# A change to a kernel

A Trainium2 kernel in raw Bass. Each change is traced through the code before it is run; then its result is given, and at the end why.

## The inputs

From the reference program:

~~~python
kernel_name = 'mk_vit_tower_d1_tok_img512_r4_8607b3'
~~~

The reference program's inputs, by name, type and shape:

~~~text
x: float32 [128, 3, 64, 64]
L0_tok_w: float32 [128, 768]
L0_tok_b: float32 [128]
L0_attn_qkv_w: float32 [384, 128]
L0_attn_proj_w: float32 [128, 128]
L0_attn_proj_b: float32 [128]
L0_ffn_router_w: float32 [128, 8]
L0_ffn_router_b: float32 [8]
L0_ffn_Wi: float32 [8, 128, 512]
L0_ffn_Wh: float32 [8, 128, 512]
L0_ffn_b: float32 [8, 512]
L0_ffn_Wo: float32 [8, 128, 128]
L0_ffn_bo: float32 [8, 128]
~~~

## The kernel

This version passes the check below. Parts that the changes do not touch are left out, as marked.

~~~python
from contextlib import ExitStack
import concourse.bass as bass
from concourse import mybir
ALU = mybir.AluOpType
ACT = mybir.ActivationFunctionType
AX_X = mybir.AxisListType.X
F32 = mybir.dt.float32
F16 = mybir.dt.float16
I32 = mybir.dt.int32
P = 128
IMAGES = 128
PATCHES = 16
TOKENS = IMAGES * PATCHES
KCH = 6
HEADS, DH = 8, 16
EXPERTS, TOPK = 8, 2
GATES = 4 * P
ROW_TILES = 4
SUPER = ROW_TILES * P
NSUPER = TOKENS // SUPER
TILES = NSUPER * ROW_TILES
STREAMS = 2
ROUNDS = NSUPER // STREAMS
LN_EPS = 1e-5
RSQRT_GUESS = float(0x5F3759DF)
NEWTON = 3
BIG = 3.0e38
TINY = 2.0 ** -100
W_TOP = 1024.0
EXPONENT = 0x7F800000
TWICE_BIAS = float(254 << 23)
IN_HI, IN_LO, HID_HI, HID_LO = range(4)
SEQ = EXPERTS * TOPK * PATCHES
HALF = SEQ // 2
UNROLL = P // PATCHES
BODIES = IMAGES // UNROLL
C_IDENT = 0
C_BAND = 128
C_OWN = 160
C_RANK = 166
C_COLS = 174
def vit_moe_lstm_kernel(nc, patches, tok_w, tok_b, qkv_w, proj_w, proj_b, router_w, router_b,
                        w_in, w_hid, gate_b, w_out, out_b, consts, out):
    with ExitStack() as ctx:
        def sb(name, shape, dt=F32):
            return ctx.enter_context(nc.sbuf_tensor(name, shape, dt))
        def sem(name):
            return ctx.enter_context(nc.semaphore(name))
        quads = [ctx.enter_context(nc.psum_tensor(f"quad{z}", [P, 4, 512], F32)) for z in range(2)]
        gate_bank = [[quads[0][:, 2 * g + par, :] for par in range(2)] for g in range(2)]
        turned = [quads[1][:, g, 0:P] for g in range(2)]
        yT_bank, y_bank = (quads[1][:, 2 + n, 0:P] for n in range(2))
        cst = sb("cst", [P, C_COLS])
# ... lines 54 to 77 left out
        B = []
# ... lines 79 to 97 left out
        xm = sb("xm", [P, 2, 2, SEQ], F16)
        h16 = sb("h16", [P, 2, 2, SEQ], F16)
        hs = sb("hs", [P, 2, SEQ])
        gt = work[:, 0:12 * P].rearrange("p (g n) -> p g n", g=2)
# ... lines 102 to 108 left out
        scr_c = nc.dram_tensor("scr_c", [IMAGES, 16, PATCHES], F32).ap()
        scr_m = nc.dram_tensor("scr_m", [IMAGES, 16, PATCHES], F16).ap()
        names = """const_in w_small_in w_out_in stage_in stage_free diff_ready top_ready top_done prep_done w_ready
            xT_ready zeroed xm_ready ones_ready passed dve_done tok_w_in routed gap_ready gexp_ready ck_ready yT_psum yT_ready y_psum y_ready y_out""".split()
        S = {n: sem(n) for n in names}
        names = """patches_in patches_first embedded hT_ready h1_tr h1_ready xn_ready xn_tr xnT_ready qkv_ready q_copied v_copied
            kx_ready scores_ready split_ready shifted exp_ready p_ready ax_ready axT_ready heads_ready oT_ready proj_ready h2_ready
            xn2_ready xn2_tr xn2T_ready xT_hi xT_lo router_ready ck_tr ckT_ready
            gates_ready ifg_ready o_ready c_ready thc_ready state_ready tr_ready h_ready hid_ready low_ready hc_done mixed m_in c_in prod_ready
            scr_stored""".split()
        pair = {n: [sem(f"{n}{z}") for z in range(2)] for n in names}
# ... lines 120 to 123 left out
        def _(sp):
            def load_patches(z, i):
                tokens = bass.ds((i * STREAMS + z) * SUPER, SUPER)
                for chunks, arrived in ((slice(0, KCH // 2), "patches_first"), (slice(KCH // 2, KCH), "patches_in")):
                    sp.dma_start(B[z]["pt"][:, chunks, :], patches_v[:, chunks, tokens]
                                 ).then_inc(pair[arrived][z], 16)
# ... lines 130 to 139 left out
            def load_expert(e):
                for dst, src in ((stage[1:P, 0, :], w_in[bass.ds(e, 1), 1:P, :]),
                                 (stage[0:1, 0, :], gate_b[bass.ds(e, 1), :].unsqueeze(1)),
                                 (stage[:, 1, :], w_hid[bass.ds(e, 1), :, :])):
                    sp.dma_start(dst, src.rearrange("e p n -> (e p) n")).then_inc(S["stage_in"], 16)
                sp.dma_start(stage[1:P, 2, :], w_in[bass.ds(e, 1), 0, :].rearrange("e n -> (e n)")
                             .partition_broadcast(P - 1)).then_inc(S["stage_in"], 16)
# ... lines 147 to 156 left out
            def load_masks(n, half):
                src = scr_m[bass.ds(2 * n, 2), :, :].rearrange("s k b -> (s k b)")
                sp.dma_start(mst[1:P, half, :], src.partition_broadcast(P - 1)).then_inc(pair["m_in"][half], 16)
            def load_weights(n, half):
                src = scr_c[bass.ds(2 * n, 2), :, :].rearrange("s k b -> (s k b)")
                sp.dma_start(cst_s[:, half, :], src.partition_broadcast(P)).then_inc(pair["c_in"][half], 16)
            def store_tile(t, n):
                sp.wait_ge(S["y_ready"], n)
                sp.sem_inc(S["passed"])
                sp.dma_start(out_v[:, bass.ds(t, 1), :], h2[:, bass.ds(t, 1), :]).then_inc(S["y_out"], 16)
            def store_routing(n):
                z, window = n % STREAMS, slice(n * SUPER, (n + 1) * SUPER)
                sp.wait_ge(pair["ckT_ready"][z], n // STREAMS + 1)
                for scr, src in ((scr_m, maskT[16:32, window]), (scr_c, ckT[0:16, window])):
                    sp.dma_start(scr[bass.ds(n * 32, 32), :, :].rearrange("s k b -> k s b"),
                                 src.rearrange("k (s b) -> k s b", b=PATCHES)).then_inc(pair["scr_stored"][z], 16)
# ... lines 173 to 181 left out
            for z in range(STREAMS):
                sp.wait_ge(pair["scr_stored"][z], 32 * ROUNDS)
            def steps(j, first, last):
                for u in range(0, UNROLL, 4):
                    if last and u == UNROLL - 4:
                        break
                    s, n = j * UNROLL + u, j * (UNROLL // 2) + (u // 2 + 2)
                    sp.wait_ge(S["xm_ready"], s + 2)
                    load_masks(n, 0)
                    sp.wait_ge(S["xm_ready"], s + 4)
                    load_masks(n + 1, 1)
                    sp.wait_ge(pair["hc_done"][1], s + 2 + 2)
                    sp.sem_inc(S["passed"])
                    load_weights(n, 0)
                    sp.wait_ge(pair["hc_done"][1], s + 4 + 2)
                    sp.sem_inc(S["passed"])
                    load_weights(n + 1, 1)
                if not first:
                    store_tile(j - 1, j + 1)
            steps(0, True, False)
# ... lines 202 to 207 left out
        def _(pe):
            def tiles(z, bank):
                return [quads[z][:, bank, t * P:(t + 1) * P] for t in range(ROW_TILES)]
            def turn_rows(z, bank, rows, ready):
                for t in range(ROW_TILES):
                    m = pe.transpose(tiles(z, bank)[t], rows[t], ident)
                m.then_inc(pair[ready][z], 1)
            def embed(z, i):
                for c in range(KCH):
                    if c % (KCH // 2) == 0:
                        pe.wait_ge(pair["patches_in" if c else "patches_first"][z], (i + 1) * 16)
                    m = pe.matmul(quads[z][:, 0, :], tokw[:, c, :], B[z]["pt"][:, c, :],
                                  start=c == 0, stop=c == KCH - 1)
                m.then_inc(pair["embedded"][z], 1)
            def warm_up(z, times):
                for _ in range(times):
                    pe.matmul(quads[z][:, 2, :], tokw[:, 0, :], tokw[:, 1:5, :], start=True, stop=True)
# ... lines 225 to 229 left out
            def attention(i, last):
# ... lines 231 to 245 left out
                for z in range(STREAMS):
# ... lines 247 to 258 left out
                    m.then_inc(pair["scores_ready"][z], 1)
                if not last:
                    pe.wait_ge(pair["split_ready"][0], i + 1)
                    embed(0, i + 1)
# ... lines 263 to 268 left out
                for z in range(STREAMS):
                    vt, axT = B[z]["vt"], B[z]["axT"].rearrange("p (r q) -> p r q", q=32)
                    if not last:
                        pe.wait_ge(pair["hT_ready"][z], i + 2)
                    pe.wait_ge(pair["axT_ready"][z], i + 1)
# ... lines 274 to 276 left out
                            for c in range(4):
                                b0 = c * 8 + t * 2
                                m = pe.matmul(quads[z][32 * c:32 * c + 32, j, t * 64:(t + 1) * 64],
                                              vt[32 * j:32 * j + 32, t, 32 * c:32 * c + 32],
                                              axT[32 * j:32 * j + 32, b0:b0 + 2, :], start=True, stop=True)
                    m.then_inc(pair["heads_ready"][z], 1)
                for z in range(STREAMS):
                    pe.wait_ge(pair["oT_ready"][z], i + 1)
                    for t in range(ROW_TILES):
                        m = pe.matmul(tiles(z, 0)[t], B[z]["oT"][:, t * P:(t + 1) * P], projw[:, :],
                                      start=True, stop=True)
                    m.then_inc(pair["proj_ready"][z], 1)
                for z in range(STREAMS):
                    pe.wait_ge(pair["xn2_ready"][z], i + 1)
                    turn_rows(z, 1, [B[z]["xn"][:, t, :] for t in range(ROW_TILES)], "xn2_tr")
                for z in range(STREAMS):
                    pe.wait_ge(pair["xn2T_ready"][z], i + 1)
                    for t in range(ROW_TILES):
                        m = pe.matmul(quads[z][:, 2, t * EXPERTS:(t + 1) * EXPERTS],
                                      B[z]["xnT"][:, t * P:(t + 1) * P], rw_sb[:, :], start=True, stop=True)
                    m.then_inc(pair["router_ready"][z], 1)
            with pe.Fori(0, ROUNDS - 1) as i:
                attention(i, False)
            attention(ROUNDS - 1, True)
            pe.wait_ge(S["ck_ready"], 1)
            for n in range(NSUPER):
                z, bank = n % STREAMS, 2 + n // STREAMS
                for t in range(ROW_TILES):
                    m = pe.transpose(tiles(z, bank)[t][0:4 * EXPERTS, :], ck[:, n * ROW_TILES + t, :], ident)
                m.then_inc(pair["ck_tr"][z], 1)
            def gates(g, par):
                return gate_bank[g][par]
            def from_inputs(g, s, par, passes=range(3)):
                pe.wait_ge(S["xm_ready"], s + 1)
                for n in passes:
                    part, w = ((0, IN_HI), (0, IN_LO), (1, IN_HI))[n]
                    for q in range(4):
                        e = 4 * g + q
                        pe.matmul(gates(g, par)[32 * q:32 * q + 32], xm[:, par, part, 32 * e:32 * e + 32],
                                  w16[:, e, w, :], start=n == 0, stop=False)
            def from_hidden(g, s, par, passes=range(3)):
                for n in passes:
                    part, w = ((0, HID_HI), (0, HID_LO), (1, HID_HI))[n]
                    if n == 0:
                        pe.wait_ge(pair["h_ready"][g], s + 1)
                    if n == 2:
                        pe.wait_ge(pair["low_ready"][g], s + 1)
                    for q in range(4):
                        e = 4 * g + q
                        m = pe.matmul(gates(g, par)[32 * q:32 * q + 32], h16[:, 1 - par, part, 32 * e:32 * e + 32],
                                      w16[:, e, w, :], start=False, stop=n == 2)
                if n == 2:
                    m.then_inc(pair["gates_ready"][g], 1)
            def turn(g, s):
                pe.wait_ge(pair["state_ready"][g], s + 1)
                pe.transpose(turned[g], state[:, g, :], ident).then_inc(pair["tr_ready"][g], 1)
            pe.wait_ge(S["w_ready"], 1)
            pe.wait_ge(S["zeroed"], 1)
            for z in range(STREAMS):
                pe.wait_ge(pair["ckT_ready"][z], ROUNDS)
            from_inputs(0, 0, 0)
            from_inputs(1, 0, 0)
            from_hidden(0, 0, 0)
            def output(t, operands):
                tokens = bass.ds(t * P, P)
                for n in operands:
                    if n == 0:
                        pe.wait_ge(S["yT_ready"], t + 1)
                        for g in range(2):
                            pe.wait_ge(pair["mixed"][g], t * UNROLL + (UNROLL + 1))
                        pe.matmul(yT_bank, bo2[:, :], ckT[0:2 * EXPERTS, tokens], start=True, stop=False)
                    else:
                        m = pe.matmul(yT_bank, wo[:, n - 1, :], mix[:, n - 1, tokens], start=False, stop=n == EXPERTS)
                if EXPERTS in operands:
                    m.then_inc(S["yT_psum"], 1)
            def turn_output(t):
                pe.wait_ge(S["yT_ready"], t + 2)
                pe.wait_ge(S["y_ready"], t + 1)
                pe.transpose(y_bank, yT, ident).then_inc(S["y_psum"], 1)
            OUTPUT_AT = [(), (0, 1), (2,), (3,), (4,), (5,), (6, 7, 8), ()]
            def steps(j, first, last):
                for u in range(UNROLL):
                    s, par = j * UNROLL + u, u % 2
                    end = last and u == UNROLL - 1
                    if not end:
                        from_inputs(0, s + 1, 1 - par, (0,))
                    if u or not first:
                        turn(1, s - 1)
                    if not first:
                        output(j - 1, OUTPUT_AT[u])
                        if u == UNROLL - 1:
                            turn_output(j - 1)
                    if not end:
                        from_inputs(0, s + 1, 1 - par, (1, 2))
                    from_hidden(1, s, par)
                    if not end:
                        from_inputs(1, s + 1, 1 - par, (0,))
                    turn(0, s)
                    if not end:
                        from_inputs(1, s + 1, 1 - par, (1, 2))
                        from_hidden(0, s + 1, 1 - par)
                if last:
                    turn(1, IMAGES - 1)
            steps(0, True, False)
            with pe.Fori(1, BODIES - 1) as j:
                steps(j, False, False)
            steps(BODIES - 1, False, True)
            output(BODIES - 1, range(EXPERTS + 1))
            turn_output(BODIES - 1)
        @block.scalar
        def _(act):
            def copy(z, i, after, dst, bank, ready):
                act.wait_ge(pair[after][z], i + 1)
                act.activation(dst, quads[z][:, bank, :], ACT.Copy).then_inc(pair[ready][z], 1)
            def own_head(z, dst, src, n, scale=C_OWN):
                return act.activation(dst, src, ACT.Identity, scale=cst[:, scale + n:scale + n + 1])
            act.wait_ge(S["w_small_in"], 16 * 6)
            act.wait_ge(S["const_in"], 16)
            def embedding(z, i):
                act.wait_ge(pair["embedded"][z], i + 1)
                act.activation(B[z]["hT"], quads[z][:, 0, :], ACT.Identity, bias=tokb[:, 0:1]
                               ).then_inc(pair["hT_ready"][z], 1)
            for z in range(STREAMS):
                embedding(z, 0)
            def attention(i, last):
                for z in range(STREAMS):
                    copy(z, i, "h1_tr", B[z]["h1_f"], 1, "h1_ready")
                for z in range(STREAMS):
                    copy(z, i, "xn_tr", B[z]["xnT"], 2, "xnT_ready")
                for z in range(STREAMS):
                    act.wait_ge(pair["qkv_ready"][z], i + 1)
                    own_head(z, B[z]["kx"][:, 0, :], quads[z][:, 1, :], 0)
                    own_head(z, B[z]["kx"][:, 1, :], quads[z][:, 1, :], 1).then_inc(pair["kx_ready"][z], 1)
                for z in range(STREAMS):
                    act.wait_ge(pair["scores_ready"][z], i + 1)
                    s_all = quads[z][:, :, 0:256].rearrange("p c (r i k) -> p c r i k", i=2, k=PATCHES)
                    for n, dst in enumerate(("s_b", "s_e")):
                        ins = own_head(z, B[z][dst].rearrange("p (c r k) -> p c r k", c=4, k=PATCHES),
                                       s_all[:, :, :, n, :], n + 2)
                    ins.then_inc(pair["split_ready"][z], 1)
                for w in range(2):
                    for z in range(STREAMS):
                        act.wait_ge(pair["shifted"][z], i * 2 + (w + 1))
                        act.activation(B[z]["s_e"], B[z]["s_b"], ACT.Exp).then_inc(pair["exp_ready"][z], 1)
                    if w == 0 and not last:
                        embedding(0, i + 1)
                for z in range(STREAMS):
                    act.wait_ge(pair["p_ready"][z], i + 1)
                    for n in range(2):
                        ins = own_head(z, B[z]["ax"].rearrange("p (r k) -> p r k", k=32)
                                       [:, :, n * PATCHES:(n + 1) * PATCHES],
                                       B[z]["s_p"].rearrange("p (r k) -> p r k", k=PATCHES), n + 2)
                    ins.then_inc(pair["ax_ready"][z], 1)
                if not last:
                    embedding(1, i + 1)
                for z in range(STREAMS):
                    act.wait_ge(pair["h2_ready"][z], i + 1)
                    act.activation(h2[:, bass.ds((i * STREAMS + z) * ROW_TILES, ROW_TILES), :], B[z]["h1"], ACT.Copy)
                for z in range(STREAMS):
                    copy(z, i, "xn2_tr", B[z]["xnT"], 1, "xn2T_ready")
                    act.wait_ge(pair["xn2T_ready"][z], i + 1)
                    act.activation(xT[:, 0, bass.ds((i * STREAMS + z) * SUPER, SUPER)], B[z]["xnT"], ACT.Copy
                                   ).then_inc(pair["xT_hi"][z], 1)
            with act.Fori(0, ROUNDS - 1) as i:
                attention(i, False)
            attention(ROUNDS - 1, True)
            act.wait_ge(S["gap_ready"], 1)
            act.activation(rt[:, 7, :], rt[:, 6, :], ACT.Exp).then_inc(S["gexp_ready"], 1)
            for n in range(NSUPER):
                z, bank, window = n % STREAMS, 2 + n // STREAMS, slice(n * SUPER, (n + 1) * SUPER)
                act.wait_ge(pair["ck_tr"][z], n // STREAMS + 1)
                act.activation(maskT[0:32, window], quads[z][0:32, bank, :], ACT.Copy)
                act.activation(ckT[:, window], quads[z][0:32, bank, :], ACT.Copy).then_inc(pair["ckT_ready"][z], 1)
            def gate_tanh(g, s, par, gates, ready):
                if ready == "ifg_ready":
                    act.wait_ge(pair["gates_ready"][g], s + 1)
                act.activation(gt[:, g, gates], gate_bank[g][par][:, gates], ACT.Tanh, scale=unscale[:, g:g + 1]
                               ).then_inc(pair[ready][g], 1)
            def cell_tanh(g, s):
                act.wait_ge(pair["c_ready"][g], s + 1)
                act.activation(thc[:, g, :], gt[:, g, 4 * P:5 * P], ACT.Tanh, scale=0.5
                               ).then_inc(pair["thc_ready"][g], 1)
            def state_high(g, s, par):
                act.wait_ge(pair["tr_ready"][g], s + 1)
                act.activation(h16[:, par, 0, g * HALF:(g + 1) * HALF], turned[g], ACT.Copy
                               ).then_inc(pair["h_ready"][g], 1)
            def state_whole(g, s, par):
                act.wait_ge(pair["hc_done"][g], s + 1)
                act.activation(hs[:, par, g * HALF:(g + 1) * HALF], turned[g], ACT.Copy
                               ).then_inc(pair["hid_ready"][g], 1)
            IFG, O = slice(0, 3 * P), slice(3 * P, 4 * P)
            act.wait_ge(S["w_ready"], 1)
            gate_tanh(0, 0, 0, IFG, "ifg_ready")
            def copy_output(t):
                act.wait_ge(S["yT_psum"], t + 1)
                act.activation(yT, yT_bank, ACT.Copy).then_inc(S["yT_ready"], 1)
            def steps(j, first, last):
                for u in range(UNROLL):
                    s, par = j * UNROLL + u, u % 2
                    if u or not first:
                        state_high(1, s - 1, 1 - par)
                    if u or not first:
                        state_whole(1, s - 1, 1 - par)
                    gate_tanh(0, s, par, O, "o_ready")
                    if u == UNROLL - 1 and not first:
                        copy_output(j - 1)
                    cell_tanh(0, s)
                    gate_tanh(1, s, par, IFG, "ifg_ready")
                    state_high(0, s, par)
                    state_whole(0, s, par)
                    gate_tanh(1, s, par, O, "o_ready")
                    cell_tanh(1, s)
                    if not (last and u == UNROLL - 1):
                        gate_tanh(0, s + 1, 1 - par, IFG, "ifg_ready")
                if last:
                    state_high(1, IMAGES - 1, 1)
                    state_whole(1, IMAGES - 1, 1)
            steps(0, True, False)
            with act.Fori(1, BODIES - 1) as j:
                steps(j, False, False)
            steps(BODIES - 1, False, True)
            copy_output(BODIES - 1)
        @block.vector
        def _(dve):
            LINKS = 86
            dve.wait_ge(S["const_in"], 16)
            dve.wait_ge(S["w_small_in"], 16 * 6)
            def weights_top(e):
                dve.wait_ge(S["diff_ready"], e + 1)
                power, minus_inverse, top = (scl[:, n:n + 1] for n in (0, 1, 8))
                chain = (lambda: dve.tensor_reduce(top, stage[:, 0:2, :].rearrange("p a n -> p (a n)"), AX_X, ALU.max,
                                                   apply_absolute_value=True),
                         lambda: dve.tensor_scalar(top, top, TINY, None, ALU.max),
                         lambda: dve.tensor_scalar(power.bitcast(I32), top.bitcast(I32), EXPONENT, None,
                                                   ALU.bitwise_and),
                         lambda: dve.tensor_scalar(top.bitcast(I32), power.bitcast(I32), -1.0, TWICE_BIAS,
                                                   ALU.mult, ALU.add),
                         lambda: dve.tensor_scalar(minus_inverse, top, -1.0, None, ALU.mult))
                for m, op in enumerate(chain):
                    if m < len(chain) - 1:
                        op().then_inc(S["top_done"], 1)
                        dve.wait_ge(S["top_done"], e * (len(chain) - 1) + (m + 1))
                    else:
                        op().then_inc(S["top_ready"], 1)
            TOPS = 4
            def attention(i, last):
                count, before = [0], [None, None]
                def one(z, op, after=None, times=(1, 1), ready=None):
                    if before[z] is not None:
                        done, per_round, n = before[z]
                        dve.wait_ge(done, i * per_round + n)
                    if after is not None:
                        dve.wait_ge(pair[after][z], i * times[0] + times[1])
                    ins = op(z)
                    if ready is not None:
                        before[z] = (pair[ready][z], times[0], times[1])
                        ins.then_inc(pair[ready][z], 1)
                    else:
                        count[0] += 1
                        before[z] = (S["dve_done"], LINKS, count[0])
                        ins.then_inc(S["dve_done"], 1)
                def both(op, after=None, times=(1, 1), ready=None):
                    for z in range(STREAMS):
                        one(z, op, after, times, ready)
                def joint(op, waits=True):
                    if waits:
                        done, per_round, n = before[1]
                        dve.wait_ge(done, i * per_round + n)
                    count[0] += 1
                    before[0] = before[1] = (S["dve_done"], LINKS, count[0])
                    op().then_inc(S["dve_done"], 1)
                def tt(out, a, b, op):
                    return dve.tensor_tensor(out, a, b, op)
                def ts(out, a, s1, s2, op0, op1=None):
                    if op1 is None:
                        return dve.tensor_scalar(out, a, s1, None, op0)
                    return dve.tensor_scalar(out, a, s1, s2, op0, op1)
                def stt(out, a, s1, b, op0, op1):
                    return dve.scalar_tensor_tensor(out=out, in0=a, scalar=s1, in1=b, op0=op0, op1=op1)
                def small(z, n, width=ROW_TILES):
                    return st[:, z, n, 0:width]
                def layernorm(src, after, ready, src_op=None):
                    for z in range(STREAMS):
                        if src_op is not None:
                            one(z, src_op, after, ready="h2_ready")
                            dve.wait_ge(pair["h2_ready"][z], i + 1)
                        elif after is not None:
                            dve.wait_ge(pair[after][z], i + 1)
                        for t in range(ROW_TILES):
                            count[0] += 1
                            dve.bn_stats(bn[:, z, t, :], B[z][src][:, t, :]).then_inc(S["dve_done"], 1)
                        before[z] = (S["dve_done"], LINKS, count[0])
                    even, odd, m2 = bn[:, :, :, 1], bn[:, :, :, 4], (bn[:, :, :, 2], bn[:, :, :, 5])
                    total, delta, var, y, t = (st[:, :, n, 0:ROW_TILES] for n in (0, 1, 3, 4, 5))
                    joint(lambda: tt(delta, even, odd, ALU.subtract))
                    joint(lambda: tt(var, *m2, ALU.add), False)
                    joint(lambda: tt(total, even, odd, ALU.add), False)
                    joint(lambda: stt(delta, delta, 0.25 * P, delta, ALU.mult, ALU.mult))
                    joint(lambda: ts(total, total, 0.5, None, ALU.mult), False)
                    joint(lambda: tt(var, delta, var, ALU.add))
                    joint(lambda: ts(var, var, 1.0 / P, LN_EPS, ALU.mult, ALU.add))
                    joint(lambda: ts(sti[:, :, :], var.bitcast(I32), 1, None, ALU.logical_shift_right))
# ... lines 579 to 590 left out
                def keys(a):
                    return a.rearrange("p (r k) -> p r k", k=PATCHES)
                def per_row(z, n):
                    return small(z, n, 32).unsqueeze(2).to_broadcast([P, 32, PATCHES])
                def own_col(n):
                    return cst[:, C_OWN + n:C_OWN + n + 1]
# ... lines 597 to 603 left out
                def shift(z, w):
                    band = cst[:, C_BAND + w * PATCHES:C_BAND + (w + 1) * PATCHES] \
                        .unsqueeze(1).to_broadcast([P, 32, PATCHES])
                    one(z, lambda z: tt(keys(B[z]["s_b"]), keys(B[z]["s_a"]), band, ALU.add))
                    one(z, lambda z: dve.tensor_reduce(small(z, 0, 32), keys(B[z]["s_b"]), AX_X, ALU.max))
                    one(z, lambda z: tt(keys(B[z]["s_b"]), keys(B[z]["s_b"]), per_row(z, 0), ALU.subtract),
                        None, (2, w + 1), "shifted")
# ... lines 611 to 613 left out
                for w in range(2):
# ... lines 615 to 618 left out
                    both(lambda z: tt(keys(B[z][dst]), keys(B[z]["s_e"]), per_row(z, 2), ALU.mult))
                    if w == 0 and not last:
                        weights_top(i * TOPS + 2)
                    if w == 0:
# ... lines 623 to 627 left out
                def parts(z, j):
                    return (quads[z][:, j, 0:256].rearrange("p (t h q) -> p t h q", t=4, h=2),
                            B[z]["oT"].rearrange("p (t j q) -> p t j q", t=4, j=4)[:, :, j, :])
# ... lines 631 to 639 left out
                        ins = stt(own, heads[:, :, 1, :], own_col(5), own, ALU.mult, ALU.add)
                    ins.then_inc(pair["oT_ready"][z], 1)
                    before[z] = (pair["oT_ready"][z], 1, 1)
                layernorm("h1", "proj_ready", "xn2_ready",
                          lambda z: tt(B[z]["h1_f"], B[z]["h1_f"], quads[z][:, 0, :], ALU.add))
                weights_top(i * TOPS + (3 if last else 4))
                for_all = lambda z: bass.ds((i * STREAMS + z) * SUPER, SUPER)
                both(lambda z: tt(xT[:, 1, for_all(z)], B[z]["xnT"], xT[:, 0, for_all(z)], ALU.subtract), "xT_hi",
                     ready="xT_lo")
                both(lambda z: tt(lg[:, LOGITS, bass.ds((i * STREAMS + z) * ROW_TILES, ROW_TILES)],
                                  quads[z][:, 2, 0:32].rearrange("p (t e) -> p t e", e=EXPERTS),
                                  rb_sb[:, :].unsqueeze(1).to_broadcast([P, ROW_TILES, EXPERTS]), ALU.add),
                     "router_ready")
                assert last or count[0] == LINKS, count[0]
            LOGITS, SCORE, FIRST, SECOND, REST, EQUAL = range(6)
            weights_top(0)
            with dve.Fori(0, ROUNDS - 1) as i:
                attention(i, False)
            attention(ROUNDS - 1, True)
            chained = [0]
            def chain(ins):
                chained[0] += 1
                ins.then_inc(S["routed"], 1)
                dve.wait_ge(S["routed"], chained[0])
            def cols(n):
                return rt[:, n, :].unsqueeze(2).to_broadcast([P, TILES, EXPERTS])
            rank = cst[:, C_RANK:C_RANK + EXPERTS].unsqueeze(1).to_broadcast([P, TILES, EXPERTS])
            dve.wait_ge(S["dve_done"], ROUNDS * LINKS)
            for n, (src, hot) in enumerate(((LOGITS, FIRST), (REST, SECOND))):
                chain(dve.tensor_reduce(rt[:, n, :], lg[:, src], AX_X, ALU.max))
                chain(dve.tensor_tensor(lg[:, EQUAL], lg[:, src], cols(n), ALU.is_equal))
                chain(dve.tensor_tensor(lg[:, SCORE], lg[:, EQUAL], rank, ALU.mult))
                chain(dve.tensor_reduce(rt[:, 2, :], lg[:, SCORE], AX_X, ALU.max))
                chain(dve.tensor_tensor(lg[:, hot], lg[:, SCORE], cols(2), ALU.is_equal))
                if n == 0:
                    chain(dve.scalar_tensor_tensor(out=lg[:, REST], in0=lg[:, FIRST], scalar=-BIG,
                                                   in1=lg[:, LOGITS], op0=ALU.mult, op1=ALU.add))
            dve.tensor_tensor(rt[:, 6, :], rt[:, 1, :], rt[:, 0, :], ALU.subtract).then_inc(S["gap_ready"], 1)
            def choice(k, rows):
                return ck[:, :, rows:rows + 16].rearrange("p t (e k) -> p t e k", k=2)[:, :, :, k]
            for k, hot in enumerate((FIRST, SECOND)):
                chain(dve.tensor_copy(choice(k, 16), lg[:, hot]))
            dve.wait_ge(S["gexp_ready"], 1)
            chain(dve.tensor_scalar(rt[:, 3, :], rt[:, 7, :], 1.0, None, ALU.add))
            chain(dve.reciprocal(rt[:, 4, :], rt[:, 3, :]))
            chain(dve.tensor_tensor(rt[:, 5, :], rt[:, 7, :], rt[:, 4, :], ALU.mult))
            for k, hot in enumerate((FIRST, SECOND)):
                chain(dve.scalar_tensor_tensor(out=choice(k, 0), in0=lg[:, hot], scalar=0.5, in1=cols(4 + k),
                                               op0=ALU.mult, op1=ALU.mult))
            dve.sem_inc(S["ck_ready"])
            for z in range(STREAMS):
                dve.wait_ge(pair["xT_lo"][z], ROUNDS)
            dve.memset(xT[0:1, 0, :], 1.0).then_inc(S["xT_ready"], 1)
            dve.memset(xT[0:1, 1, :], 0.0).then_inc(S["xT_ready"], 1)
            dve.memset(gt[:, :, 4 * P:], 0.0).then_inc(S["zeroed"], 1)
            dve.memset(h16[:, :, 0, 0:HALF], 0.0).then_inc(pair["h_ready"][0], 1)
            dve.memset(h16[:, :, 0, HALF:], 0.0).then_inc(pair["h_ready"][1], 1)
            for g in range(2):
                dve.memset(h16[:, :, 1, g * HALF:(g + 1) * HALF], 0.0).then_inc(pair["low_ready"][g], 1)
            dve.memset(prod[:, 0, 0:P], 0.0).then_inc(S["y_ready"], 1)
            dve.memset(yT, 0.0).then_inc(S["yT_ready"], 1)
            dve.wait_ge(S["zeroed"], 1)
            dve.wait_ge(S["y_ready"], 1)
            dve.wait_ge(S["yT_ready"], 1)
            for g in range(2):
                dve.wait_ge(pair["h_ready"][g], 1)
                dve.wait_ge(pair["low_ready"][g], 1)
            def products(g, s):
                dve.wait_ge(pair["ifg_ready"][g], s + 1)
                dve.scalar_tensor_tensor(out=prod[:, g, :].rearrange("p (a u) -> p a u", u=P),
                                         in0=gt[:, g, 0:2 * P].rearrange("p (a u) -> p a u", u=P), scalar=1.0,
                                         in1=gt[:, g, 2 * P:].rearrange("p (a u) -> p a u", a=2)[:, :, 0:P],
                                         op0=ALU.add, op1=ALU.mult).then_inc(pair["prod_ready"][g], 1)
            def cell(g, s):
                dve.wait_ge(pair["prod_ready"][g], s + 1)
                dve.scalar_tensor_tensor(out=gt[:, g, 4 * P:5 * P], in0=prod[:, g, P:], scalar=0.5,
                                         in1=prod[:, g, 0:P], op0=ALU.mult, op1=ALU.add
                                         ).then_inc(pair["c_ready"][g], 1)
            def cols(g):
                return slice(g * HALF, (g + 1) * HALF)
            def new_state(g, s):
                dve.wait_ge(pair["o_ready"][g], s + 1)
                dve.wait_ge(pair["thc_ready"][g], s + 1)
                dve.scalar_tensor_tensor(out=state[:, g, :], in0=gt[:, g, 3 * P:4 * P], scalar=1.0,
                                         in1=thc[:, g, :], op0=ALU.add, op1=ALU.mult
                                         ).then_inc(pair["state_ready"][g], 1)
            def state_low(g, s, par):
                dve.wait_ge(pair["h_ready"][g], s + 2)
                dve.wait_ge(pair["hid_ready"][g], s + 1)
                dve.tensor_tensor(h16[:, par, 1, cols(g)], hs[:, par, cols(g)], h16[:, par, 0, cols(g)],
                                  ALU.subtract).then_inc(pair["low_ready"][g], 1)
            def masked_input(s, par, half, in_half, count):
                dve.wait_ge(pair["m_in"][half], count)
                x_s = xT[:, :, bass.ds(s * PATCHES, PATCHES)].unsqueeze(2).to_broadcast([P, 2, 16, PATCHES])
                m_s = mst[:, half, in_half * SEQ:(in_half + 1) * SEQ].unsqueeze(1).to_broadcast([P, 2, SEQ])
                dve.tensor_tensor(xm[:, par, :, :].rearrange("p a (k b) -> p a k b", b=PATCHES), x_s,
                                   m_s.rearrange("p a (k b) -> p a k b", b=PATCHES), ALU.mult
                                   ).then_inc(S["xm_ready"], 1)
            dve.wait_ge(S["xT_ready"], 2)
            dve.wait_ge(S["ones_ready"], 5)
            masked_input(0, 0, 0, 0, 16)
            masked_input(1, 1, 0, 1, 16)
            def add_output(t):
                dve.wait_ge(S["y_psum"], t + 1)
                row = h2[:, bass.ds(t, 1), :]
                dve.tensor_tensor(row, y_bank.unsqueeze(1), row, ALU.add).then_inc(S["y_ready"], 1)
            def steps(j, first, last):
                for u in range(UNROLL):
                    s, par = j * UNROLL + u, u % 2
                    products(0, s)
                    if u or not first:
                        state_low(1, s - 1, 1 - par)
                    cell(0, s)
                    if u < UNROLL - 2 or not last:
                        n = u // 2 + 1
                        masked_input(s + 2, par, n % 2, par, j * (16 * UNROLL // 4) + (n // 2 + 1) * 16)
                    new_state(0, s)
                    products(1, s)
                    state_low(0, s, par)
                    cell(1, s)
                    new_state(1, s)
                if last:
                    state_low(1, IMAGES - 1, 1)
                if not first:
                    add_output(j - 1)
            steps(0, True, False)
            with dve.Fori(1, BODIES - 1) as j:
                steps(j, False, False)
            steps(BODIES - 1, False, True)
            add_output(BODIES - 1)
        @block.gpsimd
        def _(pool):
            for g in range(2):
                pool.memset(hs[:, g, :], 0.0).then_inc(pair["hc_done"][g], 2)
                pool.memset(hc[:, g * HALF:(g + 1) * HALF], 0.0).then_inc(pair["mixed"][g], 1)
            pool.memset(mst[0:1, :, :], 1.0).then_inc(S["ones_ready"], 1)
            pool.memset(scl[:, 7:8], 1.0 / W_TOP).then_inc(S["ones_ready"], 1)
            pool.memset(scl[:, 6:7], -W_TOP).then_inc(S["ones_ready"], 1)
            pool.memset(stage[0:1, 2, :], 0.0).then_inc(S["ones_ready"], 1)
            pool.memset(scl[:, 9:10], 0.0).then_inc(S["ones_ready"], 1)
            pool.wait_ge(S["ones_ready"], 5)
            STEPS = 9
            with pool.Fori(0, EXPERTS) as e:
                count = [0]
                def step(ins):
                    count[0] += 1
                    ins.then_inc(S["prep_done"], 1)
                    pool.wait_ge(S["prep_done"], e * STEPS + count[0])
                    pool.sem_inc(S["passed"])
                pool.wait_ge(S["stage_in"], (e + 1) * 64)
                pool.sem_inc(S["passed"])
                both, top = stage[:, 0:2, :], [scl[:, n:n + 1] for n in range(8)]
                zero2 = scl[:, 9:10].unsqueeze(2).to_broadcast([P, 2, GATES])
                step(pool.tensor_tensor(stage[:, 0, :], stage[:, 0, :], stage[:, 2, :], ALU.subtract))
                pool.sem_inc(S["diff_ready"])
                pool.wait_ge(S["top_ready"], e + 1)
                pool.sem_inc(S["passed"])
                step(pool.partition_all_reduce(scl[:, 2:4], scl[:, 0:2], P, bass.bass_isa.ReduceOp.max))
                step(pool.tensor_tensor(unscale8[:, bass.ds(e, 1)], top[2], top[7], ALU.mult))
                step(pool.tensor_tensor(top[5], top[6], top[3], ALU.mult))
                step(pool.tensor_scalar(stage[:, 0, :], stage[:, 0, :], top[5], 0.5, ALU.mult, ALU.mult))
                step(pool.tensor_scalar(stage[:, 1, :], stage[:, 1, :], top[5], 0.25, ALU.mult, ALU.mult))
                cell_gate = stage[:, 0:2, 2 * P:3 * P]
                step(pool.tensor_scalar(cell_gate, cell_gate, 2.0, None, ALU.mult))
                high, low = (w16[:, bass.ds(e, 1), n::2, :].rearrange("p e a n -> p (e a) n") for n in range(2))
                step(pool.tensor_tensor(high, both, zero2, ALU.add))
                step(pool.tensor_tensor(low, both, high, ALU.subtract))
                pool.sem_inc(S["stage_free"])
                assert count[0] == STEPS
            for e in range(EXPERTS):
                q = slice(32 * (e % 4), 32 * (e % 4) + 32)
                pool.tensor_copy(unscale[q, e // 4:e // 4 + 1], unscale8[q, e:e + 1]).then_inc(S["ones_ready"], 1)
            pool.wait_ge(S["w_out_in"], 32)
            pool.tensor_scalar(bo2[:, :], bo2[:, :], 2.0, None, ALU.mult).then_inc(S["ones_ready"], 1)
            pool.wait_ge(S["ones_ready"], 5 + EXPERTS + 1)
            pool.memset(scl[:, 0:1], 0.0).then_inc(S["w_ready"], 1)
            def weighted_state(g, s, par, half, in_half, count):
                cols = slice(g * HALF, (g + 1) * HALF)
                if g == 0:
                    pool.wait_ge(pair["c_in"][half], count)
                pool.wait_ge(pair["hid_ready"][g], s + 1)
                pool.wait_ge(pair["mixed"][g], s + 1)
                pool.tensor_tensor(hc[:, cols], hs[:, par, cols],
                                   cst_s[:, half, in_half * SEQ + g * HALF:in_half * SEQ + (g + 1) * HALF],
                                   ALU.mult).then_inc(pair["hc_done"][g], 1)
                pool.wait_ge(pair["hc_done"][g], s + 1 + 2)
                by_choice = hc[:, cols].rearrange("p (e k b) -> p e k b", k=2, b=PATCHES)
                pool.tensor_tensor(mix[:, 4 * g:4 * g + 4, bass.ds(s * PATCHES, PATCHES)], by_choice[:, :, 0, :],
                                   by_choice[:, :, 1, :], ALU.add).then_inc(pair["mixed"][g], 1)
            def steps(j, last):
                for u in range(UNROLL):
                    s, par = j * UNROLL + u, u % 2
                    for g in range(2):
                        weighted_state(g, s, par, u // 2 % 2, par, j * (16 * UNROLL // 4) + (u // 4 + 1) * 16)
            with pool.Fori(0, BODIES - 1) as j:
                steps(j, False)
            steps(BODIES - 1, True)
def kernel(x, L0_tok_w, L0_tok_b, L0_attn_qkv_w, L0_attn_proj_w, L0_attn_proj_b, L0_ffn_router_w,
           L0_ffn_router_b, L0_ffn_Wi, L0_ffn_Wh, L0_ffn_b, L0_ffn_Wo, L0_ffn_bo):
    import numpy as _np
    import concourse.bacc as _bacc
    from concourse import mybir as _mybir
    from concourse.bass_utils import run_bass_kernel_spmd as _run
    consts = _np.zeros((P, C_COLS), _np.float32)
    consts[:, C_IDENT:C_IDENT + P] = _np.eye(P, dtype=_np.float32)
    q = _np.arange(P)[:, None] % PATCHES
    k = _np.arange(PATCHES)[None, :]
    for w, size in enumerate((9, 17)):
        consts[:, C_BAND + w * PATCHES:C_BAND + (w + 1) * PATCHES] = _np.where(abs(q - k) <= size // 2, 0.0, -BIG)
# ... lines 849 to 854 left out
    side = 4
    patches = a(x).reshape(IMAGES, 3, side, 16, side, 16).transpose(1, 3, 5, 0, 2, 4).reshape(KCH * P, TOKENS)
    laid = [
        ("patches", patches),
# ... lines 859 to 874 left out
    for name, arr in laid:
        arr = _np.ascontiguousarray(arr)
        arrays[f"in_{name}_dram"] = arr
        args.append(nc.dram_tensor(f"in_{name}_dram", arr.shape, _mybir.dt.from_np(arr.dtype),
                                   kind="ExternalInput").ap())
    args.append(nc.dram_tensor("out_dram", (TOKENS, P), _mybir.dt.float32, kind="ExternalOutput").ap())
    vit_moe_lstm_kernel(nc, *args)
    r = _run(nc, [arrays], core_ids=[0])
    return r.results[0]["out_dram"].reshape(IMAGES, PATCHES, P)
~~~

## The check

Each version is built for the chip and then run in the instruction-level simulator with its race detector on. The run must end, and the outputs must be finite and agree with the reference within bounds. A version can fail by a data race, a semaphore race, a deadlock, NaN or inf, wrong values, a read of memory that it has not written, or a refusal by the build. The simulator fills memory that was never written with NaN and refuses most reads of bytes that still belong to an earlier tile. The race detector takes semaphore waits and drains, with what follows from them, as order. Queue order serves between TensorE's matmuls and transposes, except in the row-tile case below; on another engine it does not order a compute instruction's write after an earlier compute instruction's read, whatever the distance. It also counts as data races, when nothing orders them, two engines on one PSUM bank and 32-partition quadrant, reads included; two matmuls from different row tiles of one tiling mode into one bank and quadrant; and two Pool instructions in which different Q7 cores both read or both write the same 16 partitions, the cores being counted from each operand's start partition. A wait on an engine's compute instruction covers its earlier compute instructions. Most reads of SBUF or PSUM bytes last written under another tensor's name are refused, padding included.

## Change 1, to the kernel above

~~~diff
--- before.py
+++ after.py
@@ -360,12 +360,12 @@
                     end = last and u == UNROLL - 1
                     if not end:
                         from_inputs(0, s + 1, 1 - par, (0,))
-                    if u or not first:
-                        turn(1, s - 1)
                     if not first:
                         output(j - 1, OUTPUT_AT[u])
                         if u == UNROLL - 1:
                             turn_output(j - 1)
+                    if u or not first:
+                        turn(1, s - 1)
                     if not end:
                         from_inputs(0, s + 1, 1 - par, (1, 2))
                     from_hidden(1, s, par)
@@ -456,11 +456,8 @@
                 act.wait_ge(pair["c_ready"][g], s + 1)
                 act.activation(thc[:, g, :], gt[:, g, 4 * P:5 * P], ACT.Tanh, scale=0.5
                                ).then_inc(pair["thc_ready"][g], 1)
-            def state_high(g, s, par):
-                act.wait_ge(pair["tr_ready"][g], s + 1)
-                act.activation(h16[:, par, 0, g * HALF:(g + 1) * HALF], turned[g], ACT.Copy
-                               ).then_inc(pair["h_ready"][g], 1)
             def state_whole(g, s, par):
+                act.wait_ge(pair["h_ready"][g], s + 2)
                 act.wait_ge(pair["hc_done"][g], s + 1)
                 act.activation(hs[:, par, g * HALF:(g + 1) * HALF], turned[g], ACT.Copy
                                ).then_inc(pair["hid_ready"][g], 1)
@@ -474,22 +471,18 @@
                 for u in range(UNROLL):
                     s, par = j * UNROLL + u, u % 2
                     if u or not first:
-                        state_high(1, s - 1, 1 - par)
-                    if u or not first:
                         state_whole(1, s - 1, 1 - par)
                     gate_tanh(0, s, par, O, "o_ready")
                     if u == UNROLL - 1 and not first:
                         copy_output(j - 1)
                     cell_tanh(0, s)
                     gate_tanh(1, s, par, IFG, "ifg_ready")
-                    state_high(0, s, par)
                     state_whole(0, s, par)
                     gate_tanh(1, s, par, O, "o_ready")
                     cell_tanh(1, s)
                     if not (last and u == UNROLL - 1):
                         gate_tanh(0, s + 1, 1 - par, IFG, "ifg_ready")
                 if last:
-                    state_high(1, IMAGES - 1, 1)
                     state_whole(1, IMAGES - 1, 1)
             steps(0, True, False)
             with act.Fori(1, BODIES - 1) as j:
@@ -723,6 +716,9 @@
                 dve.scalar_tensor_tensor(out=state[:, g, :], in0=gt[:, g, 3 * P:4 * P], scalar=1.0,
                                          in1=thc[:, g, :], op0=ALU.add, op1=ALU.mult
                                          ).then_inc(pair["state_ready"][g], 1)
+            def state_high(g, s, par):
+                dve.wait_ge(pair["tr_ready"][g], s + 1)
+                dve.tensor_copy(h16[:, par, 0, cols(g)], turned[g]).then_inc(pair["h_ready"][g], 1)
             def state_low(g, s, par):
                 dve.wait_ge(pair["h_ready"][g], s + 2)
                 dve.wait_ge(pair["hid_ready"][g], s + 1)
@@ -746,19 +742,23 @@
             def steps(j, first, last):
                 for u in range(UNROLL):
                     s, par = j * UNROLL + u, u % 2
+                    if u or not first:
+                        state_high(1, s - 1, 1 - par)
                     products(0, s)
+                    cell(0, s)
                     if u or not first:
                         state_low(1, s - 1, 1 - par)
-                    cell(0, s)
                     if u < UNROLL - 2 or not last:
                         n = u // 2 + 1
                         masked_input(s + 2, par, n % 2, par, j * (16 * UNROLL // 4) + (n // 2 + 1) * 16)
                     new_state(0, s)
+                    state_high(0, s, par)
                     products(1, s)
+                    cell(1, s)
                     state_low(0, s, par)
-                    cell(1, s)
                     new_state(1, s)
                 if last:
+                    state_high(1, IMAGES - 1, 1)
                     state_low(1, IMAGES - 1, 1)
                 if not first:
                     add_output(j - 1)
~~~

### Trace

1. Hunks, in order.
   - PE `steps`: `turn(1, s - 1)` (bank `turned[1]`, `state`, `tr_ready[1]`) moves behind `output(...)` and `turn_output(j - 1)`.
   - ACT: `state_high` is deleted. `state_whole` gains `act.wait_ge(pair["h_ready"][g], s + 2)`. The three calls in `steps` go.
   - DVE: a new `state_high` reads `turned[g]` (quads[1] banks 0 and 1), writes `h16[:, par, 0, cols(g)]` and increments `h_ready`.
   - DVE `steps`: `state_high` calls are added, and `cell` moves ahead of `state_low`.

2. Is the DVE copy legal? It reads fp32 from PSUM and writes F16 to SBUF. The PSUM page of the Trainium skill lets VectorE read any dtype there; the 4-byte restriction is on PSUM writes. `cols` is defined before `new_state` in the DVE block. Legal.

3. Can DVE and ACT collide on `turned[g]`? Each `h_ready[g]` starts at 1 from the memset. `state_whole(g, s)` waits for s+2, which is reached only when `state_high(g, s)` has completed. The two reads are therefore ordered.

4. Can PE overwrite `turned[0]` too early? `turn(0, s+1)` waits `state_ready[0]` >= s+2, from `new_state(0, s+1)`, which waits `o_ready[0]` >= s+2. ACT issues that `gate_tanh(0, s+1, ..., O)` after `state_whole(0, s)`, and a wait covers earlier instructions. DVE's own `state_high(0, s)` precedes `new_state(0, s+1)` as well. For g = 1, ACT runs `state_whole(1, s)` before `gate_tanh(1, s+1, O)`. Both banks are covered.

5. `state_high(0, s)` overwrites the half of `h16` that `state_low(0, s-2)` read on the same queue. Does a wait order them? The low increment is waited for by PE in `from_hidden(0, s-1)`, whose `gates_ready[0]` is waited for by ACT before `ifg_ready[0]`, and `products(0, s-1)` waits for that. The PE reads of that half lie in the same `from_hidden(0, s-1)`. Ordered.

6. DVE reorder: `cell(0, s)` still waits `prod_ready[0]` >= s+1. `state_low(1, s-1)` waits `h_ready[1]` >= s+1 and `hid_ready[1]` >= s. It needs ACT's `state_whole(1, s-1)`, which ACT issues before `gate_tanh(0, s, O)`. Nothing in that ACT call needs the moved `state_low`, so this pair alone creates no cycle.

7. First trips, j = 0. With `first` True, PE issues no output. At s = 1, PE passes `from_inputs(0, 2, ...)` on `xm_ready` >= 3, from `masked_input(2)` at step 0, then `turn(1, 0)` on `state_ready[1]` >= 1. DVE gets `tr_ready[1]` = 1, then `h_ready[1]` = 2, and ACT's `state_whole(1, 0)` passes its wait for 2. The chain advances.

8. Body j = 1, u = 1, s = 9: does `output(0, (0, 1))` block the later `turn(1, 8)`? It waits `yT_ready` >= 1 (the memset) and `mixed[g]` >= 9. The last mix is of step 7, whose g = 1 half needs `state_whole(1, 7)`, issued by ACT in step 8 and dependent on `turn(1, 7)` in PE's step 8. There `OUTPUT_AT[0]` is empty. No circle. For u = 2 to 6, `output` has no waits.

9. Body j = 1, u = 7, s = 15: what must pass before `turn(1, 14)`? PE runs `output(0, ())`, then `turn_output(0)`, which waits `S["yT_ready"]` >= 2 and `S["y_ready"]` >= 1. The memset gives `yT_ready` = 1; the second increment comes only from ACT's `copy_output(0)`. `yT_psum` for it reached 1 at u = 6, so the copy's own wait is satisfied.

10. When does ACT issue `copy_output(0)`? In step 15 its order is `state_whole(1, 14, 0)`, `gate_tanh(0, 15, 1, O, ...)`, `copy_output(0)`. `state_whole(1, 14)` now waits `h_ready[1]` >= 16. The memset plus copies of steps 0 to 13 give 15. The sixteenth is DVE's `state_high(1, 14)`, which waits `tr_ready[1]` >= 15. The transposes of steps 0 to 13 give 14; the fifteenth is `turn(1, 14)`, behind PE's blocked `turn_output(0)`.

11. Could another route release it? `yT_ready` has only the memset and `copy_output`, and the latter is called only at u = 7 or after the last body. Circle: PE waits for ACT's copy, ACT for DVE's copy, DVE for PE's transpose. Each wait is earlier in its stream than what the next engine needs, so timing cannot open it. Before the change, `turn(1, s - 1)` preceded `turn_output`, so the circle was open.

12. Weighing: the accesses in steps 3 to 5 are ordered, so no race appears before s = 15. The left-out lines add no visible `yT_ready` or `tr_ready` source. The forecast is a certain hang in body 1 at `turn_output(0)`.

Verdict before the run: it deadlocks (chance of passing: 2 in 100).

### Result

The version deadlocked.

~~~text
DeadlockException: Deadlock detected!
simulate(): machine quiescent with 8 timeline(s) still parked — deadlock:
  Core 0: PE waits for ACT, ACT waits for DVE, DVE waits for PE.
  The program has branches, so an instruction said to be still to come may never run.
  Core 0: PE is stuck at I-2042 (EventSemaphore, just before kernel.py:355): yT_ready (Sem122) is 1 and must be >= 2. ACT I-2964 (Activation, kernel.py:469) would add 1, but comes 3 instructions after I-2960, where ACT is stuck; 2 more instructions would add to it.
  Core 0: ACT is stuck at I-2960 (EventSemaphore, just before kernel.py:462): h_ready1 (Sem205) is 15 and must be >= 16. DVE I-3940 (TensorCopy, kernel.py:721) adds 1 on each pass of its loop, and DVE is stuck in that loop at I-4188; 16 more instructions would add to it.
  Core 0: DVE is stuck at I-4188 (TensorCopy, kernel.py:721): tr_ready1 (Sem203) is 14 and must be >= 15. PE I-1536 (Matmult, kernel.py:332) adds 1 on each pass of its loop, and PE is stuck in that loop at I-2042; 16 more instructions would add to it.
  Core 0: SP is stuck at I-217 (EventSemaphore, just before kernel.py:162): hc_done1 (Sem211) is 16 and must be >= 18. PL I-4579 (TensorTensor, kernel.py:822) adds 1 on each pass of its loop, and PL is stuck in that loop at I-4732; 15 more instructions would add to it.
  Core 0: PL is stuck at I-4732 (EventSemaphore, just before kernel.py:822): hid_ready1 (Sem207) is 14 and must be >= 15. ACT I-2835 
~~~

## Trying a fix

Steps 9 to 11 found it. PE's I-2042 is `turn_output(0)`, with `yT_ready` 1 of 2; ACT's I-2960 is `state_whole(1, 14)`, with `h_ready1` 15 of 16; DVE's I-4188 is `state_high(1, 14)`, with `tr_ready1` 14 of 15. Only `turn_output` must follow `turn(1, s - 1)`; `output` may precede it.

~~~diff
--- before.py
+++ after.py
@@ -363,8 +363,8 @@
                     if not first:
                         output(j - 1, OUTPUT_AT[u])
-                        if u == UNROLL - 1:
-                            turn_output(j - 1)
                     if u or not first:
                         turn(1, s - 1)
+                    if not first and u == UNROLL - 1:
+                        turn_output(j - 1)
                     if not end:
                         from_inputs(0, s + 1, 1 - par, (1, 2))
~~~

`turn(1, 14)` now runs before the wait for the output copy, so `state_high(1, 14)`, `state_whole(1, 14)` and `copy_output(0)` can follow in turn. Counts stay unchanged. `output` at u = 1 needs the mix of the previous body, whose last transpose ran at u = 0. Later bodies repeat these relations. The main risk is a race in the moved DVE copies on the trips that the hang cut off; the waits through `gates_ready` and `ifg_ready` order their writes of `h16`, and those on `tr_ready` and `state_ready` their reads of `turned[g]`. Chance of passing: 88 in 100.

The patched version passed the check.

The pass confirms that the circle is gone and, for the checker, that the moved DVE copies are ordered; no chip ran the patched version. The patch cures the fault and keeps `output` ahead of `turn(1, s - 1)`; only `turn_output` returns behind it. That `turn_output` must follow `turn(1, s - 1)` holds for ACT's order as printed. By the waits, placing ACT's `copy_output(j - 1)` ahead of `state_whole(1, s - 1, 1 - par)` would open the circle too; this was not run.

## Why change 1 failed

The deciding rule comes from the code: each engine takes its waits in stream order, so a wait must not stand ahead of the instruction that its own producer depends on. In the first kernel, `turn(1, s - 1)` stood before `turn_output`, which protected these lines. A chip would hang too (not run): the Trainium skill's page on debugging hangs lists unsatisfiable semaphore waits as a cause.

The trace in hindsight. The forecast of a deadlock was right, and steps 9 to 11, which decided it, hold.

The deadlock itself says nothing of the races weighed in steps 3 to 5 on the trips that the hang cut off. The patched version passed with the DVE `state_high` unchanged, which settles those accesses for the checker, not for the chip. Steps 11 and 12 take it that the left-out lines add no source of `yT_ready`. The message fits this: it counts one ACT instruction and 2 more still to add to it, as many as the printed calls of `copy_output` (the loop body, the last body and after it).

To carry over. When a copy moves to another engine and a wait on it is added ahead of other work there, follow that wait back to its producer on each engine, and check that no instruction before the producer waits for the work now held up, including at the loop index where a rare call runs.
